# Transformer layers with attention and routed experts over four 512-token sequences

A Trainium2 kernel in raw Bass, and a series of changes to it. Each change is traced through the code, then its result is given.

The kernel keeps the 2048 token rows in `X` and adds each attention and expert result to it. `Queues` collects one instruction list per engine in a single tracing pass; each compute engine has a counting semaphore, each DMA group has its own, and an instruction waits for the tokens it is given, which earlier ones returned. `attention` walks 64 heads: `stack` loads operands by DMA, TensorE forms scores into PSUM banks, ScalarE writes exponentials into slots, and `value_matmuls` multiplies them by `Vs` a group of four heads later. In layers 2 and 3 `advance` spins the `experts` generator beside it, which scatters token rows to DRAM by expert, runs shared and routed tiles with weights in `RB`, and gathers the results back. Between the layer 2 and layer 3 experts, `load_w3` refills `RB`.

## The inputs

The reference program's inputs, by name, type and shape:

~~~text
L0_attn_x: float32 [4, 512, 128]
L0_attn_Wq: float32 [128, 128]
L0_attn_Wk: float32 [128, 128]
L0_attn_Wv: float32 [128, 128]
L0_attn_Wo: float32 [128, 128]
L0_attn_W_down_kv: float32 [128, 32]
L0_attn_W_up_k: float32 [32, 128]
L0_attn_W_up_v: float32 [32, 128]
L0_ffn_U1: float32 [128, 32]
L0_ffn_V1: float32 [32, 512]
L0_ffn_b1: float32 [512]
L0_ffn_U2: float32 [512, 32]
L0_ffn_V2: float32 [32, 128]
L0_ffn_b2: float32 [128]
L1_attn_u: float32 [128]
L1_attn_W: float32 [384, 128]
L1_attn_b: float32 [384]
L1_attn_gamma: float32 [128]
L1_attn_beta: float32 [128]
L1_ffn_w_gate: float32 [352, 128]
L1_ffn_w_up: float32 [352, 128]
L1_ffn_w_down: float32 [128, 352]
L2_attn_basis_q: float32 [32, 128]
L2_attn_phase_q: float32 [128, 32]
L2_attn_amp_q: float32 [128, 32]
L2_attn_basis_k: float32 [32, 128]
L2_attn_phase_k: float32 [128, 32]
L2_attn_amp_k: float32 [128, 32]
L2_attn_basis_v: float32 [32, 128]
L2_attn_phase_v: float32 [128, 32]
L2_attn_amp_v: float32 [128, 32]
L2_attn_basis_o: float32 [32, 128]
L2_attn_phase_o: float32 [128, 32]
L2_attn_amp_o: float32 [128, 32]
L2_ffn_router_w: float32 [128, 32]
L2_ffn_w_gate: float32 [32, 128, 96]
L2_ffn_w_up: float32 [32, 128, 96]
L2_ffn_w_down: float32 [32, 96, 128]
L2_ffn_sh_gate: float32 [128, 256]
L2_ffn_sh_up: float32 [128, 256]
L2_ffn_sh_down: float32 [256, 128]
L2_ffn_sh_gate_w: float32 [128, 1]
L3_attn_wq: float32 [128, 128]
L3_attn_bq: float32 [128]
L3_attn_wk: float32 [128, 128]
L3_attn_bk: float32 [128]
L3_attn_wv: float32 [128, 128]
L3_attn_bv: float32 [128]
L3_attn_wo: float32 [128, 128]
L3_attn_bo: float32 [128]
L3_attn_rot_cos: float32 [512, 4]
L3_attn_rot_sin: float32 [512, 4]
L3_ffn_Wg: float32 [128, 16]
L3_ffn_W1: float32 [16, 128, 256]
L3_ffn_b1: float32 [16, 256]
L3_ffn_W11: float32 [16, 128, 256]
L3_ffn_b11: float32 [16, 256]
L3_ffn_W2: float32 [16, 256, 128]
L3_ffn_b2: float32 [16, 128]
L3_ffn_Ws1: float32 [128, 512]
L3_ffn_bs1: float32 [512]
L3_ffn_Ws11: float32 [128, 512]
L3_ffn_bs11: float32 [512]
L3_ffn_Ws2: float32 [512, 128]
L3_ffn_bs2: float32 [128]
~~~

## The kernel

This version passes the check below. Parts that the changes do not touch are left out, as marked.

~~~python
import numpy as np
from contextlib import ExitStack
import concourse.bass as bass
from concourse import mybir
F32 = mybir.dt.float32
BF16 = mybir.dt.bfloat16
I32 = mybir.dt.int32
ALU = mybir.AluOpType
ACT = mybir.ActivationFunctionType
AX = mybir.AxisListType
NB, S, D = 4, 512, 128
NT = NB * S // 128
H, DH = 16, 8
C0 = 10000.0
MAGIC = 12582912.0
NEG = -3.0e38
CH2 = 26
CH3 = 36
class Queues:
    def __init__(self, nc, ctx):
        self.nc, self.ctx = nc, ctx
        self.names = ("pe", "dve", "act", "pool", "sp")
        self.sem = {n: ctx.enter_context(nc.semaphore("q_" + n)) for n in self.names}
        self.count = {n: 0 for n in self.names}
        self.todo = {n: [] for n in self.names}
        self.seen = {n: {} for n in self.names}
# ... lines 27 to 45 left out
    def _put(self, en, fn, deps, inc):
        waits = self._waits(en, deps)
        def go(e):
            for sem, val in waits:
                e.wait_ge(sem, val)
            ins = fn(e)
            if inc is not None:
                ins.then_inc(*inc)
        self.todo[en].append(go)
    def call(self, en, fn, *deps):
        self.wait_only(en, *deps)
        self.todo[en].append(fn)
    def last(self, en):
        return (en, self.sem[en], self.count[en]) if self.count[en] else None
    def op(self, en, fn, *deps):
        self.count[en] += 1
        self._put(en, fn, deps, (self.sem[en], 1))
        return (en, self.sem[en], self.count[en])
    def quiet(self, en, fn, *deps):
        self._put(en, fn, deps, None)
    def group(self, name):
        return [name, self.ctx.enter_context(self.nc.semaphore("d_" + name)), 0]
    def dma(self, en, grp, out, in_, *deps, **kw):
        grp[2] += 16
        self._put(en, lambda e: e.dma_start(out, in_, **kw), deps, (grp[1], 16))
        return (grp[0], grp[1], grp[2])
    def wait_only(self, en, *deps):
        waits = self._waits(en, deps)
        def go(e):
            for sem, val in waits:
                e.wait_ge(sem, val)
        self.todo[en].append(go)
    def run(self, block):
        @block.tensor
        def _(e):
            for f in self.todo["pe"]:
                f(e)
        @block.vector
        def _(e):
            for f in self.todo["dve"]:
                f(e)
        @block.scalar
        def _(e):
            for f in self.todo["act"]:
                f(e)
        @block.gpsimd
        def _(e):
            for f in self.todo["pool"]:
                f(e)
        @block.sync
        def _(e):
            for f in self.todo["sp"]:
                f(e)
def program(nc, T, out):
    with ExitStack() as ctx:
        build(nc, ctx, T, out)
def build(nc, ctx, T, out):
    q = Queues(nc, ctx)
    def sb(name, shape, dt=F32):
        return ctx.enter_context(nc.sbuf_tensor(name, shape, dt))
    def dve(fn, *deps, chain=True):
        return q.op("dve", fn, *deps, q.last("dve") if chain else None)
    def act(fn, *deps, chain=True):
        return q.op("act", fn, *deps, q.last("act") if chain else None)
    def pool(fn, *deps, chain=True):
        return q.op("pool", fn, *deps, q.last("pool") if chain else None)
    def pe(fn, *deps):
        return q.op("pe", fn, *deps)
    def peq(fn, *deps):
        q.quiet("pe", fn, *deps)
    def mm(o, l, r, st=True, sp=True):
        return lambda e: e.matmul(o, l, r, start=st, stop=sp)
    def copy(en, o, i, *deps, chain=True):
        if en == "act":
            return act(lambda e: e.copy(o, i), *deps, chain=chain)
        if en == "pool":
            return pool(lambda e: e.tensor_copy(o, i), *deps, chain=chain)
        return dve(lambda e: e.tensor_copy(o, i), *deps, chain=chain)
    def tt(o, a, b, op, *deps, chain=True):
        return dve(lambda e: e.tensor_tensor(o, a, b, op), *deps, chain=chain)
    def ts(o, a, s1, s2, op0, op1, *deps, chain=True):
        if op1 is None:
            return dve(lambda e: e.tensor_scalar(o, a, s1, None, op0), *deps, chain=chain)
        return dve(lambda e: e.tensor_scalar(o, a, s1, s2, op0, op1), *deps, chain=chain)
    def stt(o, a, s, b, op0, op1, *deps, chain=True):
        return dve(lambda e: e.scalar_tensor_tensor(out=o, in0=a, scalar=s, in1=b, op0=op0, op1=op1),
                   *deps, chain=chain)
    def actf(o, i, f, *deps, chain=True, **kw):
        return act(lambda e: e.activation(o, i, f, **kw), *deps, chain=chain)
    X = sb("X", [128, NT, D])
    XN = sb("XN", [128, NT, D])
    XT = sb("XT", [128, NB * S])
    YT = XN[:, :, :].rearrange("p n d -> p (n d)")
    RA = sb("RA", [128, 22528])
    RB = sb("RB", [128, 13824])
    PR = [RA[:, 12288 + 2048 * i:12288 + 2048 * i + 2048].rearrange("p (a k) -> p a k", a=4) for i in range(5)]
# ... lines 142 to 146 left out
    QK = sb("QK", [128, 2, 512])
# ... lines 148 to 153 left out
    R = sb("R", [128, 512])
# ... lines 155 to 169 left out
    PS = ctx.enter_context(nc.psum_tensor("PS", [128, 8, 512], F32))
# ... lines 171 to 202 left out
    Y = RB[:, 2048:4096].rearrange("p (u j k) -> p u j k", u=2, j=2)
# ... lines 204 to 210 left out
    d_ones = nc.dram_tensor("d_ones", (3, 4, 512), BF16, kind="Internal").ap()
    t_ones = q.dma("sp", q.group("ones"), d_ones.rearrange("c h t -> (c h t)").rearrange("(p k) -> p k", p=128), oneb[:, 0:48], t_on1)
    NT2, NT3 = 96, 48
    xd = [nc.dram_tensor(f"xd{i}", (n * 128, 128), F32, kind="Internal").ap() for i, n in enumerate((NT2, NT3))]
    yd = [nc.dram_tensor(f"yd{i}", (n * 128, 128), F32, kind="Internal").ap() for i, n in enumerate((NT2, NT3))]
# ... lines 216 to 222 left out
    def stats(src, deps):
        for n in range(NT):
            dve(lambda e, n=n: e.bn_stats(st[:, n, :], src[:, n, :]), deps, chain=False)
        t = q.last("dve")
        for n in range(NT):
            dve(lambda e, n=n: e.bn_aggr(mv[:, n, :], st[:, n, :]), t, chain=False)
        t = ts(sd[:, :], mv[:, :, 1], 1e-5, None, ALU.add, None)
        t = act(lambda e: e.sqrt(sd[:, :], sd[:, :]), t)
        return dve(lambda e: e.reciprocal(rs[:, :], sd[:, :]), t)
    def norm(src, dst, deps):
        t = stats(src, deps)
        toks = []
        for n in range(NT):
            toks.append(ts(dst[:, n, :], src[:, n, :], mv[:, n, 0:1], rs[:, n:n + 1], ALU.subtract, ALU.mult, t, chain=False))
        return toks
    def transpose4(bk, srcs, deps):
        for j, s in enumerate(srcs):
            fn = lambda e, j=j, s=s: e.transpose(bank[bk][0:s.shape[-1], j * 128:j * 128 + s.shape[0]], s, ident[0:s.shape[0], 0:s.shape[0]])
            if j == len(srcs) - 1:
                t = pe(fn, deps, free[bk], t_c)
            else:
                peq(fn, deps, free[bk], t_c)
        return t
    def to_features(src, dst, toks, more=None):
        res = []
        for i in range(4):
            bk = 4 + i
            t = transpose4(bk, [src[:, 4 * i + j, :] for j in range(4)], toks[4 * i:4 * i + 4])
            t = copy("act" if i % 2 else "dve", dst[:, 512 * i:512 * i + 512], bank[bk], t, more, chain=False)
            free[bk] = [t]
            res.append(t)
        return res
    xl = [[] for _ in range(NT)]
    def back_to_x(b, src, dep, bk):
        t = transpose4(bk, [src[:, 128 * j:128 * j + 128] for j in range(4)], [dep])
        xv = X[:, 4 * b:4 * b + 4, :].rearrange("p n d -> p (n d)")
        t2 = tt(xv, bank[bk], xv, ALU.add, t, xl[4 * b:4 * b + 4])
        free[bk] = [t2]
        for j in range(4):
            xl[4 * b + j] = [t2]
        return t, t2
    scr = [nc.dram_tensor(f"scr{i}", (128, 3, 2, 512), BF16, kind="Internal").ap() for i in range(8)]
    scr3 = [nc.dram_tensor(f"scr3{i}", (8, 3, 2, 16, 16, 32), BF16, kind="Internal").ap() for i in range(4)]
    def split_to_dram(layer, b, toks):
        g1 = q.group(f"s{layer * 4 + b}")
        en = pool if layer == 0 else dve
# ... lines 269 to 279 left out
    g_stk = [q.group(f"k{i}") for i in range(4)]
    def stack(layer, n, t_w, wait_buf):
        b, u = n // 4, n % 4
        g2 = g_stk[u]
        for c in range(9):
            for w in range(2):
                part = c // 3 if w == 0 else c % 3
                if layer < 2:
                    src = scr[layer * 4 + b][32 * u:32 * u + 32, part, w, :].rearrange("(h d) t -> d h t", d=8)
                else:
                    src = scr3[b][:, part, w, 4 * u:4 * u + 4, :, :].rearrange("d h g t -> d h (g t)")
                t_r = q.dma("sp", g2, stk[8 * c:8 * c + 8, u, w, :, :], src, t_w, wait_buf)
        if layer:
            t_r = q.dma("sp", g2, stk[72:75, u, 1, :, :], d_ones, t_ones, wait_buf)
        return t_r
    def spin(g):
        try:
            next(g)
            return True
        except StopIteration:
            return False
    def value_group(st, b, hg, finish):
        t1 = copy("act", OT4[:, :], bank[st["pvb"]], st["pv"], st.get("ot4"), chain=False)
        free[st["pvb"]] = [t1]
# ... lines 304 to 317 left out
        st["otok"] = t
        if st["layer"] < 3:
            t = copy("act", OTf[:, :], bank[7], t, st.get("otf"), chain=False)
        else:
            t = copy("act", OTf[:, :].rearrange("p (t g) -> p g t", g=16), bank[7].rearrange("p (g t) -> p g t", g=16), t, st.get("otf"), chain=False)
        free[7] = [t]
        yield
        for x in finish(b, t, st):
            yield
    turns = [0]
    def turn():
        turns[0] = 6 - turns[0]
        return turns[0]
    def attention(layer, prep, finish, begin, rate=0.0, moe=None):
        st = {"layer": layer, "pvb": 6 if layer == 0 else 7, "otok": t_zero, "otf": t_tri}
        st_free = {}
        slot_free = [[begin] for _ in range(6)]
        pt_slot = [RB[:, 4096 + 2048 * i:4096 + 2048 * i + 2048].rearrange("p (a k) -> p a k", a=4) for i in range(4)] + PR[3:5]
        p_free = [[begin] for _ in range(3)]
        y_free = [None, None]
        nm_free = {}
        running, loading = [], []
        written = {}
        ready = {}
        vready = {}
        exp_t, evac_t, m_ready = {}, {}, {}
        total = 64
        lidx = 0 if layer == 0 else layer - 1
        def unit(n):
            return (n // 4) % 4, n % 4
        def value_matmuls(k, kt):
            if k < 4 or k % 4 or k > total:
                return
            g = k // 4 - 1
            b = g // 4
            for j in range(4):
                n = 4 * g + j
                fn = mm(bank[st["pvb"]][32 * j:32 * j + 32, :], Vs[:, b % 2, kt, 9 * (n % 16):9 * (n % 16) + 32], slots(n)[:, kt, :], kt == 0, kt == 3)
                if kt == 3 and j == 3:
                    t = pe(fn, evac_t[n], vready[b], free[st["pvb"]])
                else:
                    peq(fn, evac_t[n], vready[b], free[st["pvb"]])
            if kt < 3:
                return
            st["pv"] = t
            st[("v", b % 2)] = t
            running.insert(0, value_group(st, b, g % 4, finish))
            for j in range(4):
                slot_free[(k - 4 + j) % nslot] = [t]
# ... lines 367 to 402 left out
        def exps0(n, u):
            pb, nb = n % 3, n % 4
            for j in range(2):
                qt = 2 * u + j
                t4 = actf(PR[pb][:, qt, :], Y[:, u, j, :], ACT.Exp, st[("y", u)], p_free[pb], chain=False, bias=nm[:, nb, qt:qt + 1])
            exp_t.setdefault(n, []).append(t4)
            y_free[u] = t4
            nm_free[(nb, u)] = t4
        def turn0(n, u):
            pb = n % 3
            sl = pt_slot[n % 6]
            for kt in (2 * u, 2 * u + 1):
# ... lines 415 to 423 left out
                evac_t.setdefault(n, []).append(t)
            p_free[pb] = [q.last("pe")]
        def stage0(n, k):
            for u in range(2):
                if n < total:
                    scores0(n, u)
                if 0 <= k < total:
                    turn0(k, u)
                if n < total:
                    exps0(n, u)
                for kt in (2 * u, 2 * u + 1):
                    value_matmuls(k, kt)
        def rowmax(n, qt):
            u, h = unit(n)
            g = n // 4
            bk = turn()
            t = pe(mm(bank[bk], stk[0:72, u, 0, h, 128 * qt:128 * qt + 128], stk[0:72, u, 1, h, :]), ready[n // 4], free[bk])
            c = 4 * (n % 4) + qt
            t = dve(lambda e: e.tensor_reduce(nmx[:, g % 3, c:c + 1], bank[bk], AX.X, ALU.max, negate=True),
                    t, nm_free.get(g % 3), chain=False)
            free[bk] = [t]
            st["nm"] = t
            if n % 4 == 3 and qt == 3:
                loading.append(maxima(g))
        def weights(n, kt):
            u, h = unit(n)
            bk = 1 + 4 * (kt % 2)
            t = pe(mm(bank[bk], stk[0:75, u, 1, h, 128 * kt:128 * kt + 128], stk[0:75, u, 0, h, :]), m_ready[n // 4], free[bk])
            t = actf(PR[n % 5][:, kt, :], bank[bk], ACT.Exp, t, slot_free[n % 5], chain=False)
            free[bk] = [t]
            evac_t.setdefault(n, []).append(t)
            st_free[n // 4] = q.last("pe")
        def stage2(n, k):
            for i in range(4):
                if n < total:
                    rowmax(n, i)
                if 0 <= k < total:
                    weights(k, i)
                value_matmuls(k, i)
                advance(rate)
        def advance(n):
            st["credit"] += n
            while st["credit"] >= 1.0:
                st["credit"] -= 1.0
                for m in moe:
                    spin(m)
        def load(b):
            old = st.get("tw")
            for x in prep(b, st):
                if st.get("tw") is not old:
                    written[b] = st["tw"]
                    while st["n"] < 16 * (b - 1) + lag:
                        yield
                yield
            written[b] = st["tw"]
            vready[b] = st["tv"]
        lag = 2 if layer == 0 else 6
        nslot = 6 if layer == 0 else 5
        slots = (lambda n: pt_slot[n % 6]) if layer == 0 else (lambda n: PR[n % 5])
        st["credit"] = 0.0
        st["n"] = 0
        for x in load(0):
            pass
        ready[0] = stack(lidx, 0, written[0], list(begin))
        yield
        for n in range(total + lag + 2):
            k = n - lag
            st["n"] = n
            if n < total:
                if n % 16 == 1 and n // 16 + 1 < 4:
                    loading.append(load(n // 16 + 1))
                u = n // 4 + 1
                if n % 4 == 0 and u < 16:
                    ready[u] = stack(lidx, u, written[u // 4], [st_free.get(u - 4), begin])
            (stage0 if layer == 0 else stage2)(n, k)
            for gs in (running, loading):
                for g in list(gs):
                    if not spin(g):
                        gs.remove(g)
        while running:
            for g in list(running):
                if not spin(g):
                    running.remove(g)
        for m in moe or ():
            while spin(m):
                pass
    tn = norm(X, XN, [t_x])
    xt = to_features(XN, XT, tn)
    t_wkv = tt(W4[:, 1, :], W4[:, 1, :], W4[:, 2, :], ALU.add, t_c)
    def bs(b):
        return slice(512 * b, 512 * b + 512)
    Hb = PR[0]
    small = R
    th = None
    tprev = None
    for b in range(4):
        t = pe(mm(bank[0][0:32, :], U1, XT[:, bs(b)]), xt[b], t_w0, free[0])
        tp = copy("dve", R[0:32, :], bank[0][0:32, :], t, tprev)
        free[0] = [tp]
# ... lines 523 to 569 left out
    def finish0(b, dep, state):
        t = pe(mm(bank[7], W4[:, 3, :], OTf[:, :]), dep, free[7])
        state["otf"] = t
        t = tt(fin[:, :], bank[7], YT[:, bs(b)], ALU.add, t, state.get("fin"))
        free[7] = [t]
        yield
        t, t2 = back_to_x(b, fin, t, 7)
        state["fin"] = t
        xdone.append(t2)
# ... lines 579 to 615 left out
    XM = RA[:, 16640:18688].rearrange("p (n d) -> p n d", n=16)
# ... lines 617 to 632 left out
    SC = RA[:, 16400:16432].rearrange("p (u k) -> p u k", u=2)
# ... lines 634 to 750 left out
    TWO_PI = 2.0 * np.pi
# ... lines 752 to 776 left out
    resT = R[0:96, :]
    def prep2(b, st):
        buf, w_v = b % 2, st.get(("v", b % 2))
        t = pe(mm(bank[7][0:96, :], baT2[:, 0:96], XT[:, bs(b)]), xt[b], t_wt2, free[7])
# ... lines 781 to 799 left out
    x2 = []
    def finish2(b, dep, state):
        t = pe(mm(bank[7][0:32, :], baT2[:, 96:128], OTf[:, :]), dep, free[7])
        state["otf"] = t
        t = copy("dve", lat, bank[7][0:32, :], t, state.get("lat"))
        free[7] = [t]
        yield
        t = pe(mm(bank[7], woT2[:, :], lat), t, free[7])
        state["lat"] = t
        t = copy("act", fin[:, :], bank[7], t, state.get("fin"))
        free[7] = [t]
        yield
        t, t2 = back_to_x(b, fin, t, 7)
        state["fin"] = t
        x2.append(t2)
    begin2, beside2 = [pe1, act1, dve1], []
    att2 = attention(2, prep2, finish2, begin2, 2.44, beside2)
    next(att2)
    IDX = RA[:, 8192:8256].bitcast(I32).rearrange("p (n j) -> p n j", j=4)
    WJ = RA[:, 8256:8320].rearrange("p (n j) -> p n j", j=4)
    TE = RA[0:1, 8320:8416].bitcast(I32)
    SG = RA[:, 8416:8432]
    XG = RA[:, 8448:9216].rearrange("p (u t k) -> p u t k", u=3, t=2)
    XGT = RA[:, 9216:9472].rearrange("p (u k) -> p u k", u=2)
    HB = RA[:, 9472:9984].rearrange("p (u k) -> p u k", u=2)
    HT = RA[:, 9984:10496].rearrange("p (u c k) -> p u c k", u=2, c=2)
    YO = RA[:, 10496:10880].rearrange("p (u k) -> p u k", u=3)
    BI = RA[0:54, 10880:11136].bitcast(BF16)
    SELB = RA[0:54, 11136:12288].bitcast(BF16)
    LG = RA[:, 12288:14336]
    VS = RA[:, 14848:15360]
    EQ = RA[:, 15360:15872]
    MB = RA[:, 15872:16128].bitcast(BF16)
    MC = RA[:, 16128:16416].bitcast(BF16)
    CN = RA[:, 16416:16544].rearrange("p (u e) -> p u e", u=4)
    CM = RA[0:1, 16640:19712]
    V8 = RA[:, 19712:19840].rearrange("p (n e) -> p n e", n=16)
    def routing(ne, k, w, ncol, ntile, wdeps, xt, prior):
        L = LG[:, 0:16 * 40].rearrange("p (n e) -> p n e", n=16)
        E = LG[:, 640:640 + 16 * 36].rearrange("p (n e) -> p n e", n=16)
        M = LG[:, 1280:1280 + 16 * 40].rearrange("p (n e) -> p n e", n=16)
# ... lines 841 to 888 left out
        cm = CM[:, 0:ntile * ne].rearrange("p (i e) -> p i e", e=ne)
        tt(cm, irow[0:1, 0:ntile].unsqueeze(2).broadcast_to([1, ntile, ne]), inc[0:1, :].unsqueeze(1).broadcast_to([1, ntile, ne]), ALU.is_ge)
        dve(lambda e: e.tensor_reduce(EQ[0:1, 0:ntile], cm, AX.X, ALU.add))
        ts(EQ[0:1, 0:ntile], EQ[0:1, 0:ntile], float(ne - 1), None, ALU.min, None)
        t_te = copy("dve", TE[:, 0:ntile], EQ[0:1, 0:ntile])
        ev = E[:, :, 0:ne]
        tt(ev, ev, m3, ALU.mult, t_e)
        dve(lambda e: e.tensor_reduce(sd[:, :], ev, AX.X, ALU.add))
        dve(lambda e: e.reciprocal(rs[:, :], sd[:, :]))
        tt(ev, ev, rs[:, :].unsqueeze(2).broadcast_to([128, 16, ne]), ALU.mult)
        eq = EQ[:, 0:16 * ne].rearrange("p (n e) -> p n e", e=ne)
        for j in range(k):
            tt(eq, vs, V8[:, :, j:j + 1].broadcast_to([128, 16, ne]), ALU.is_equal)
            tt(eq, eq, ev, ALU.mult)
            dve(lambda e, j=j: e.tensor_reduce(WJ[:, :, j], eq, AX.X, ALU.add))
        t = ts(WJ[:, :, 0:k], WJ[:, :, 0:k], 0.5, None, ALU.mult, None)
        return [t_ix, t_te, t]
    beg3 = [pe1, act1, dve1, t_wt2, t_wt2b]
    g_w3a = q.group("w3a")
    for i, n in enumerate("qkvo"):
        q.dma("sp", g_w3a, W4[:, i, :], T["L3_attn_w" + n], beg3)
    brow = row1[:, 0:512]
    for i, n in enumerate("qkv"):
        q.dma("sp", g_w3a, brow[:, 128 * i:128 * i + 128], T["L3_attn_b" + n].rearrange("(p c) -> p c", p=1))
    wg3 = wsm[:, 64:80]
    q.dma("sp", g_w3a, wg3, T["L3_ffn_Wg"], beg3)
    BFt = RA[0:18, 19840:20352]
    BPt = RA[0:18, 20352:21120].bitcast(BF16).rearrange("p (c k) -> p c k", c=3)
    SLt = RA[0:54, 21120:21888]
    g_b3 = q.group("b3")
    for c, n in enumerate(("1", "11")):
        q.dma("sp", g_b3, BFt[0:16, 256 * c:256 * c + 256], T["L3_ffn_b" + n], beg3)
        q.dma("sp", g_b3, BFt[16:18, 256 * c:256 * c + 256], T["L3_ffn_bs" + n].rearrange("(s i) -> s i", s=2), beg3)
    t_sl = None
    for i in range(3):
        t = q.dma("sp", g_b3, SLt, T["k_sel3"][:, 768 * i:768 * i + 768], beg3, t_sl)
        t_sl = pool(lambda e, i=i: e.tensor_copy(SELB[:, 768 * i:768 * i + 768], SLt[:, :]), t)
    t_b3 = t
    t = pool(lambda e: e.tensor_copy(BPt[:, 0, :], BFt[:, :]), t_b3)
    t = pool(lambda e: e.tensor_tensor(BFt[:, :], BFt[:, :], BPt[:, 0, :], ALU.subtract), t)
    t = pool(lambda e: e.tensor_copy(BPt[:, 1, :], BFt[:, :]), t)
    t = pool(lambda e: e.tensor_tensor(BPt[:, 2, :], BFt[:, :], BPt[:, 1, :], ALU.subtract), t)
    B2 = W5[0:54, 2, 0:64].bitcast(BF16)
    g_bu = q.group("bu")
    BFu = RA[0:18, 22272:22400]
    BPu = RA[0:18, 21888:22080].bitcast(BF16).rearrange("p (c k) -> p c k", c=3)
    q.dma("sp", g_bu, BFu[0:16, :], T["L3_ffn_b2"], beg3)
    q.dma("sp", g_bu, BFu[16:17, :], T["L3_ffn_bs2"].rearrange("(p c) -> p c", p=1), beg3)
    t_b2 = q.dma("sp", g_bu, BFu[17:18, :], T["L3_attn_bo"].rearrange("(p c) -> p c", p=1), beg3)
    t2 = pool(lambda e: e.tensor_tensor(BFu, BFu, BFu, ALU.add), t_b2)
    t2 = pool(lambda e: e.tensor_copy(BPu[:, 0, :], BFu), t2)
    t2 = pool(lambda e: e.tensor_tensor(BFu, BFu, BPu[:, 0, :], ALU.subtract), t2)
    t2 = pool(lambda e: e.tensor_copy(BPu[:, 1, :], BFu), t2)
    t2 = pool(lambda e: e.tensor_tensor(BPu[:, 2, :], BFu, BPu[:, 1, :], ALU.subtract), t2)
    d_b2 = nc.dram_tensor("d_b2", (3, 18, 128), BF16, kind="Internal").ap()
    g_b2 = q.group("b2")
    t2 = q.dma("sp", g_b2, d_b2.rearrange("c e k -> e c k"), BPu, t2)
    t_b2 = q.dma("sp", g_b2, B2, d_b2.rearrange("c e k -> (c e) k"), t2, beg3)
    d_b3 = nc.dram_tensor("d_b3", (3, 18, 512), BF16, kind="Internal").ap()
    g_b3b = q.group("b3b")
    t = q.dma("sp", g_b3b, d_b3.rearrange("c e k -> e c k"), BPt[:, :, :], t)
    t_b3 = q.dma("sp", g_b3b, BI, d_b3.rearrange("c e k -> (c e) k"), t)
    rc, rsn = bsm[:, 20:24], bsm[:, 24:28]
    q.dma("sp", g_w3a, rc, T["L3_attn_rot_cos"][511:512, :].broadcast_to([128, 4]))
    t_w3a = q.dma("sp", g_w3a, rsn, T["L3_attn_rot_sin"][511:512, :].broadcast_to([128, 4]))
    g_sc = q.group("sc")
    g_xg = [q.group(f"xg{i}") for i in range(3)]
    g_yo = [q.group(f"yo{i}") for i in range(3)]
    g_ga = [q.group(f"ga{i}") for i in range(6)]
    def scatter(d, n, j, *deps):
        g_sc[2] += 16
        q._put("pool", lambda e: e.indirect_dma_start(d, bass.IndirectOffsetOnAxis(ap=IDX[:, n, j:j + 1], axis=0), XN[:, n, :], None),
               deps, (g_sc[1], 16))
        return (g_sc[0], g_sc[1], g_sc[2])
    def gather(g, o, d, n, j, *deps):
        g[2] += 16
        q._put("pool", lambda e: e.indirect_dma_start(o, None, d, bass.IndirectOffsetOnAxis(ap=IDX[:, n, j:j + 1], axis=0)),
               deps, (g[1], 16))
        return (g[0], g[1], g[2])
    def experts(lx, k, ntile, nexp, ff, dn0, shared, gate, bias, t_r, deps, after, slow):
        t_ix, t_te, t_wj = t_r
        nsh = len(shared)
        items = shared + list(range(ntile))
        xg_free, xgt_free, hb_free, ht_free, yo_free = [None] * 3, [None] * 2, [None] * 2, [None] * 2, [None] * 3
        xg_t, xgt_t, hb_t, vals = {}, {}, {}, {}
        sc = [(n, j) for n in range(16) for j in range(k)]
        t_sc = [None]
        stores = []
        def rows(r):
            if r < ntile:
                u = r // 2 % 3
                xg_t[r] = xg_t[r + 1] = q.dma("sp", g_xg[u], XG[:, u, :, :], xd[lx][128 * r:128 * r + 256, :].rearrange("(t p) d -> p t d", p=128), t_sc[0], xg_free[u])
        def turned(i):
            if i >= len(items) or i < nsh:
                return
            r = i - nsh
            u = r // 2 % 3
            def offsets(e):
                v = nc.values_load(TE[0:1, r:r + 1], engines=[mybir.EngineType.PE], min_val=0, max_val=nexp - 1,
                                   skip_runtime_bounds_check_because="a count of experts, cut to the last one on the chip")
                vals[i] = (e.snap(v * (2 * ff)), e.snap(v * (128 * ((ff + 127) // 128)) + dn0), e.snap(v * 128) if bias is not None else None)
            q.call("pe", offsets, t_te)
            t = pe(lambda e: e.transpose(bank[2][:, 0:128], XG[:, u, r % 2, :], ident[:, :]), xg_t[r], free[2])
            xg_free[u] = t
            xgt_t[i] = copy("act", XGT[:, i % 2, :], bank[2][:, 0:128], t, xgt_free[i % 2], chain=False)
            free[2] = [xgt_t[i]]
        def hidden(i):
            if i >= len(items):
                return
            bk = 3 + i % 2
            if i < nsh:
                n, wgu, f, be = items[i][0], items[i][1], items[i][2], items[i][4]
                lhs = XT[:, 128 * n:128 * n + 128]
                t = pe(mm(bank[bk][:, 0:2 * f], lhs, wgu, True, bias is None), deps, free[bk])
                if bias is not None:
                    t = pe(mm(bank[bk][:, 0:2 * f], SELB[:, 128 * be:128 * be + 128], BI[:, :], False, True))
            else:
                f = ff
                lhs = XGT[:, i % 2, :]
                t = pe(lambda e: e.matmul(bank[bk][:, 0:2 * f], lhs, RB[:, bass.ds(vals[i][0], 2 * f)], start=True, stop=bias is None),
                       deps, xgt_t[i], free[bk])
                if bias is not None:
                    t = pe(lambda e: e.matmul(bank[bk][:, 0:2 * f], SELB[:, bass.ds(vals[i][2], 128)], BI[:, :], start=False, stop=True))
                xgt_free[i % 2] = t
            h = HB[:, i % 2, 0:f]
            hb_t[i] = [t, actf(h, bank[bk][:, 0:f], ACT.Tanh, t, hb_free[i % 2], chain=False, scale=0.5)]
        def gated(i):
            if i >= len(items):
                return
            bk = 3 + i % 2
            f = items[i][2] if i < nsh else ff
            h = HB[:, i % 2, 0:f]
            t = hb_t[i]
            t2 = stt(h, h, 1.0, bank[bk][:, 0:f], ALU.add, ALU.mult, t, chain=False)
            t2 = tt(h, h, bank[bk][:, f:2 * f], ALU.mult, t2, chain=False)
            free[bk] = [t[1], t2]
            hb_t[i] = t2
        def hturned(i):
            f = items[i][2] if i < nsh else ff
            m = min(f, 128)
            for c in range(0, f, 128):
                fn = lambda e, c=c: e.transpose(bank[2][0:m, c:c + 128], HB[:, i % 2, c:c + m], ident[:, :])
                t = pe(fn, hb_t[i], free[2])
            hb_free[i % 2] = t
            nc_ = (f + 127) // 128
            t = copy("act", HT[0:m, i % 2, 0:nc_, :], bank[2][0:m, 0:128 * nc_].rearrange("p (c k) -> p c k", k=128), t, ht_free[i % 2], chain=False)
            free[2] = [t]
            hb_t[i] = t
        def down(i):
            f = items[i][2] if i < nsh else ff
            m = min(f, 128)
            nc_ = (f + 127) // 128
            o = bank[3 + i % 2][:, 0:128]
            if bias is not None:
                if i < nsh:
                    fn = mm(o, SELB[:, 128 * items[i][4]:128 * items[i][4] + 128], B2, True, False)
                else:
                    fn = lambda e: e.matmul(o, SELB[:, bass.ds(vals[i][2], 128)], B2, start=True, stop=False)
                peq(fn, free[3 + i % 2])
            for c in range(nc_):
                first = c == 0 and bias is None
                if i < nsh:
                    fn = mm(o, HT[0:m, i % 2, c, :], items[i][3][c], first, c == nc_ - 1)
                else:
                    def fn(e, c=c, first=first):
                        return e.matmul(o, HT[0:m, i % 2, c, :], RB[0:m, bass.ds(vals[i][1] + 128 * c, 128)], start=first, stop=c == nc_ - 1)
                t = pe(fn, hb_t[i], free[3 + i % 2])
            ht_free[i % 2] = t
            if i < nsh:
                n = items[i][0]
                t = stt(X[:, n, :], bank[3 + i % 2][:, 0:128], gate(n), X[:, n, :], ALU.mult, ALU.add, t, xl[n], chain=False)
                xl[n] = [t]
            else:
                r = i - nsh
                t = copy("dve", YO[:, i % 3, :], bank[3 + i % 2][:, 0:128], t, yo_free[i % 3], chain=False)
                yo_free[i % 3] = q.dma("sp", g_yo[i % 3], yd[lx][128 * r:128 * r + 128, :], YO[:, i % 3, :], t)
            free[3 + i % 2] = [t]
        hidden(0)
        yield
        gated(0)
        yield
        for i in range(len(items)):
            left = nsh - 5 - i
            for _ in range(-(-len(sc) // left) if left > 0 else len(sc)):
                t_sc[0] = scatter(xd[lx], *sc.pop(0), t_ix, t_zero, deps)
            r = i - nsh + 4
            if r >= 0 and r % 2 == 0:
                rows(r)
            hturned(i)
            yield
            for _ in range(slow if i < nsh - 4 else 0):
                yield
            hidden(i + 1)
            yield
            gated(i + 1)
            turned(i + 2)
            yield
            down(i)
            yield
        t_done = q.last("pe")
        for _ in range(10):
            yield
        bufs = [XG[:, i, 0, :] for i in range(3)] + [YO[:, i, :] for i in range(3)]
        buf_free = [[xg_free, yo_free]] * 6
        pairs = [(n, j) for n in range(16) for j in range(k)]
        got = []
        for i in range(len(pairs) + 6):
            if i >= 6:
                n, j = pairs[i - 6]
                u = i % 6
                t = stt(X[:, n, :], bufs[u], WJ[:, n, j:j + 1], X[:, n, :], ALU.mult, ALU.add, got[i - 6], t_wj, xl[n], chain=False)
                xl[n] = [t]
                buf_free[u] = t
            if i == len(pairs):
                after(t_done)
            if i < len(pairs):
                got.append(gather(g_ga[i % 6], bufs[i % 6], yd[lx], *pairs[i], buf_free[i % 6]))
            yield
            yield
    w3gu = RB[:, 0:9216].rearrange("p (e i) -> p e i", e=18)
    w3d = RB[:, 9216:13824].rearrange("p (c k) -> p c k", k=128)
    g_w3 = q.group("w3")
    w3_t = []
    def load_w3(t):
        for i, (n, shn) in enumerate((("W1", "Ws1"), ("W11", "Ws11"))):
            q.dma("sp", g_w3, w3gu[:, 16:18, 256 * i:256 * i + 256], T["L3_ffn_" + shn].rearrange("h (s i) -> h s i", s=2), t)
            q.dma("sp", g_w3, w3gu[:, 0:16, 256 * i:256 * i + 256], T["L3_ffn_" + n].rearrange("e h i -> h e i"), t)
        q.dma("sp", g_w3, w3d[:, 32:36, :], T["L3_ffn_Ws2"].rearrange("(c p) h -> p c h", p=128), t)
        w3_t.append(q.dma("sp", g_w3, w3d[:, 0:32, :], T["L3_ffn_W2"].rearrange("e i h -> (e i) h").rearrange("(c p) h -> p c h", p=128), t))
    for n in range(16):
        xl[n] = [tn[n]]
    t_r = routing(32, 4, rw, 33, NT2, [t_w2a], xt, [pe1])
    shared2 = [(n, s2gu, 256, [s2d[:, c, :] for c in range(2)], None) for n in range(16)]
    moe2 = experts(0, 4, NT2, 32, 96, 6656, shared2, lambda n: SG[:, n:n + 1], None, t_r, [t_w2, xt, tn], lambda t: load_w3(t), 3)
    begin2.extend(q.last(n) for n in ("pe", "dve", "act", "pool"))
    beside2.append(moe2)
    for _ in att2:
        pass
    pe2 = q.last("pe")
    pe2b, act2b, dve2b = q.last("pe"), q.last("act"), q.last("dve")
    tn = norm(X, XN, [xl])
    xt = to_features(XN, XT, tn)
    wT3 = wT[:, 256:512].rearrange("p (c k) -> p c k", c=2)
    wr3 = wT[:, 0:256].rearrange("p (c k) -> p c k", c=2)
# ... lines 1133 to 1154 left out
    t_wr = rope(br3, brow[:, 0:256], 1)
    def prep3(b, st):
        buf, w_v = b % 2, st.get(("v", b % 2))
        t1 = None
        for w in range(2):
            peq(mm(bank[7], wr3[:, w, :], XT[:, bs(b)], True, False), xt[b], t_wr, t_on, free[7])
            t = pe(mm(bank[7], br3[:, 128 * w:128 * w + 128], ones[:, :], False, True))
            sc = 1.0 / float(np.float32(np.sqrt(8))) if w == 0 else 1.0
            t1 = act(lambda e, w=w, sc=sc: e.mul(QK[:, w, :], bank[7], sc), t, st.get("qk"))
            free[7] = [t1]
            yield
# ... lines 1166 to 1168 left out
        for j in range(4):
            peq(mm(bank[7][:, 128 * j:128 * j + 128], XT[:, 512 * b + 128 * j:512 * b + 128 * j + 128], wT3[:, 0, :], True, False), free[7])
            t = pe(mm(bank[7][:, 128 * j:128 * j + 128], ones[:, 0:128], brow[:, 256:384], False, True))
        v7 = bank[7].rearrange("p (a k g d) -> p a k g d", a=4, k=4, g=4)
        vo = V9[:, buf, :, :, :].rearrange("p k (a r) s -> p a k r s", r=4)
        first = True
        for r in range(4):
            for g in range(4):
                tv = copy("dve" if r % 2 else "act", vo[32 * g:32 * g + 32, :, :, r, 0:8], v7[32 * r:32 * r + 32, :, :, g, :], t, w_v, chain=False)
        free[7] = [q.last("dve"), q.last("act")]
        st["tv"] = [q.last("dve"), q.last("act")]
    x3 = []
    def finish3(b, dep, state):
        t = pe(mm(bank[7], wT3[:, 1, :], OTf[:, :]), dep, free[7])
        state["otf"] = t
        t = copy("act", fin[:, :], bank[7], t, state.get("fin"))
        free[7] = [t]
        yield
        t, t2 = back_to_x(b, fin, t, 7)
        state["fin"] = t
        x3.append(t2)
    begin3, beside3 = [pe2b, act2b, dve2b], []
    att3 = attention(3, prep3, finish3, begin3, 1.5, beside3)
    next(att3)
    for n in range(16):
        xl[n] = [tn[n]]
    t_r = routing(16, 2, wg3, 16, NT3, [t_w3a], xt, [pe2b, t_sl])
    shared3 = [(n, w3gu[:, 16 + s_, :], 256, [w3d[:, 32 + 2 * s_ + c, :] for c in range(2)], 16 + s_) for n in range(16) for s_ in range(2)]
    moe3 = experts(1, 2, NT3, 16, 256, 9216, shared3, lambda n: 0.5, True, t_r, [w3_t, t_b3, t_b2, t_sl, xt, tn], lambda t: None, 0)
    begin3.extend(q.last(n) for n in ("pe", "dve", "act", "pool"))
    beside3.append(moe3)
    for _ in att3:
        pass
    return store(q, nc, ctx, out, X, [xl])
def store(q, nc, ctx, out, X, deps):
    g = q.group("out")
    t = q.dma("sp", g, out.rearrange("b s d -> (b s) d").rearrange("(n p) d -> p n d", p=128), X[:, :, :], deps)
    q.wait_only("sp", t)
    block = ctx.enter_context(nc.Block())
    q.run(block)
_INS = ['L0_attn_x', 'L0_attn_Wq', 'L0_attn_Wk', 'L0_attn_Wv', 'L0_attn_Wo', 'L0_attn_W_down_kv', 'L0_attn_W_up_k',
# ... lines 1210 to 1214 left out
        'L2_ffn_sh_up', 'L2_ffn_sh_down', 'L2_ffn_sh_gate_w', 'L3_attn_wq', 'L3_attn_bq', 'L3_attn_wk', 'L3_attn_bk',
        'L3_attn_wv', 'L3_attn_bv', 'L3_attn_wo', 'L3_attn_bo', 'L3_attn_rot_cos', 'L3_attn_rot_sin', 'L3_ffn_Wg',
        'L3_ffn_W1', 'L3_ffn_b1', 'L3_ffn_W11', 'L3_ffn_b11', 'L3_ffn_W2', 'L3_ffn_b2', 'L3_ffn_Ws1', 'L3_ffn_bs1',
        'L3_ffn_Ws11', 'L3_ffn_bs11', 'L3_ffn_Ws2', 'L3_ffn_bs2']
def constants():
    i = np.arange(S, dtype=np.float32)
    decay = np.exp(np.float32(-0.01 * 0.01) * np.abs(i[:, None] - i[None, :])).astype(np.float32)
    sel3 = (np.arange(18 * 128)[None, :] // 128 == np.arange(54)[:, None] % 18).astype(np.float32)
    tri = np.triu(np.ones((128, 128), np.float32), 1)
    iota = np.arange(96, dtype=np.float32)[None, :]
    return {"k_ident": np.eye(128, dtype=np.float32), "k_decay": decay, "k_tri": tri, "k_iota": iota, "k_sel3": sel3}
def kernel(**inputs):
# ... lines 1227 to 1232 left out
    for name in _INS:
        a = _np.ascontiguousarray(inputs[name])
        arrays[f"in_{name}"] = a
        args[name] = nc.dram_tensor(f"in_{name}", a.shape, _mybir.dt.from_np(a.dtype), kind="ExternalInput").ap()
    for name, a in constants().items():
        arrays[name] = a
        args[name] = nc.dram_tensor(name, a.shape, _mybir.dt.from_np(a.dtype), kind="ExternalInput").ap()
    o = nc.dram_tensor("out_0", (NB, S, D), _mybir.dt.float32, kind="ExternalOutput").ap()
# ... lines 1241 to 1244 left out
~~~

## The check

Each version is built for the chip and then run in the instruction-level simulator with its race detector on. The run must end, and the outputs must be finite and agree with the reference within bounds. A version can fail by a data race (a PSUM bank conflict among them), a semaphore race, a deadlock, NaN or inf, wrong values, a read of memory that it has not written, or a refusal by the build. The simulator fills memory that was never written with NaN and refuses most reads of bytes that still belong to an earlier tile.

## Change 1, to the kernel above

~~~diff
--- before.py
+++ after.py
@@ -1085,9 +1085,7 @@
             yield
             down(i)
             yield
-        t_done = q.last("pe")
-        for _ in range(10):
-            yield
+        after(q.last("pe"))
         bufs = [XG[:, i, 0, :] for i in range(3)] + [YO[:, i, :] for i in range(3)]
         buf_free = [[xg_free, yo_free]] * 6
         pairs = [(n, j) for n in range(16) for j in range(k)]
@@ -1099,8 +1097,6 @@
                 t = stt(X[:, n, :], bufs[u], WJ[:, n, j:j + 1], X[:, n, :], ALU.mult, ALU.add, got[i - 6], t_wj, xl[n], chain=False)
                 xl[n] = [t]
                 buf_free[u] = t
-            if i == len(pairs):
-                after(t_done)
             if i < len(pairs):
                 got.append(gather(g_ga[i % 6], bufs[i % 6], yd[lx], *pairs[i], buf_free[i % 6]))
             yield
~~~

The change calls `after(q.last("pe"))` as soon as the loop over `items` ends, where it used to run after the gathers had been issued. Two things are to be checked: whether the token passed to `load_w3` covers every matmul that reads the earlier weights in `RB`, and whether the `sp` queue, holding `load_w3`'s waits ahead of later `stack` loads, closes no cycle of waits.

`hidden` and `down` are where the expert loop reads its weights: shared ones through `items[i]`, routed ones through `bass.ds` slices of `RB`. All 112 items of layer 2 are put before `after(q.last("pe"))`, the point at which `t_done` was read. Matmuls complete in program order (the Trainium skill, "TensorE: Matmul & The Clock Gate"), so this count covers them, `peq` ones included. The gathers and their `stt` use `bufs`, `WJ` and `X`, and layer 2 keeps its exponentials in `PR`, part of `RA`. No weight read lies past the token.

The generator yields 2 + 112 · 4 + 12 · 3 = 486 times first, and `stage2` spins it 4 · 2.44 = 9.76 times per `n`. The six DMAs therefore enter `sp` at `n` = 49, ahead of the `stack` loads of 52 and 56. `_put` computes its waits at once, from tokens of instructions put earlier. `down(111)` needs nothing queued behind `load_w3`, and `rowmax(56, 0)`, which needs the load of 52, stands behind it on `pe`. The earliest-put unfinished instruction can always proceed, so no cycle closes.

Verdict: it passes the check.

Result: the version passed the check.

## Change 2, to the kernel above

~~~diff
--- before.py
+++ after.py
@@ -328,11 +328,13 @@
     def turn():
         turns[0] = 6 - turns[0]
         return turns[0]
-    def attention(layer, prep, finish, begin, rate=0.0, moe=None):
+    def attention(layer, prep, finish, begin, rate=0.0, moe=None, p6=None, p6_free=None):
         st = {"layer": layer, "pvb": 6 if layer == 0 else 7, "otok": t_zero, "otf": t_tri}
         st_free = {}
         slot_free = [[begin] for _ in range(6)]
         pt_slot = [RB[:, 4096 + 2048 * i:4096 + 2048 * i + 2048].rearrange("p (a k) -> p a k", a=4) for i in range(4)] + PR[3:5]
+        p_slot = PR + [p6]
+        slot_free[5] = [begin, p6_free]
         p_free = [[begin] for _ in range(3)]
         y_free = [None, None]
         nm_free = {}
@@ -449,7 +451,7 @@
             u, h = unit(n)
             bk = 1 + 4 * (kt % 2)
             t = pe(mm(bank[bk], stk[0:75, u, 1, h, 128 * kt:128 * kt + 128], stk[0:75, u, 0, h, :]), m_ready[n // 4], free[bk])
-            t = actf(PR[n % 5][:, kt, :], bank[bk], ACT.Exp, t, slot_free[n % 5], chain=False)
+            t = actf(p_slot[n % 6][:, kt, :], bank[bk], ACT.Exp, t, slot_free[n % 6], chain=False)
             free[bk] = [t]
             evac_t.setdefault(n, []).append(t)
             st_free[n // 4] = q.last("pe")
@@ -478,8 +480,8 @@
             written[b] = st["tw"]
             vready[b] = st["tv"]
         lag = 2 if layer == 0 else 6
-        nslot = 6 if layer == 0 else 5
-        slots = (lambda n: pt_slot[n % 6]) if layer == 0 else (lambda n: PR[n % 5])
+        nslot = 6
+        slots = (lambda n: pt_slot[n % 6]) if layer == 0 else (lambda n: p_slot[n % 6])
         st["credit"] = 0.0
         st["n"] = 0
         for x in load(0):
@@ -813,7 +815,7 @@
         state["fin"] = t
         x2.append(t2)
     begin2, beside2 = [pe1, act1, dve1], []
-    att2 = attention(2, prep2, finish2, begin2, 2.44, beside2)
+    att2 = attention(2, prep2, finish2, begin2, 2.44, beside2, RB[:, 11008:13056].rearrange("p (a k) -> p a k", a=4))
     next(att2)
     IDX = RA[:, 8192:8256].bitcast(I32).rearrange("p (n j) -> p n j", j=4)
     WJ = RA[:, 8256:8320].rearrange("p (n j) -> p n j", j=4)
@@ -965,19 +967,21 @@
         q._put("pool", lambda e: e.indirect_dma_start(o, None, d, bass.IndirectOffsetOnAxis(ap=IDX[:, n, j:j + 1], axis=0)),
                deps, (g[1], 16))
         return (g[0], g[1], g[2])
-    def experts(lx, k, ntile, nexp, ff, dn0, shared, gate, bias, t_r, deps, after, slow):
+    def experts(lx, k, ntile, nexp, ff, dn0, shared, gate, bias, t_r, deps, after, slow, spare=None):
         t_ix, t_te, t_wj = t_r
         nsh = len(shared)
         items = shared + list(range(ntile))
         xg_free, xgt_free, hb_free, ht_free, yo_free = [None] * 3, [None] * 2, [None] * 2, [None] * 2, [None] * 3
         xg_t, xgt_t, hb_t, vals = {}, {}, {}, {}
-        sc = [(n, j) for n in range(16) for j in range(k)]
-        t_sc = [None]
-        stores = []
+        for n in range(16):
+            for j in range(k):
+                t_sc = scatter(xd[lx], n, j, t_ix, t_zero, deps)
+        if spare is not None:
+            spare.append(t_sc)
         def rows(r):
             if r < ntile:
                 u = r // 2 % 3
-                xg_t[r] = xg_t[r + 1] = q.dma("sp", g_xg[u], XG[:, u, :, :], xd[lx][128 * r:128 * r + 256, :].rearrange("(t p) d -> p t d", p=128), t_sc[0], xg_free[u])
+                xg_t[r] = xg_t[r + 1] = q.dma("sp", g_xg[u], XG[:, u, :, :], xd[lx][128 * r:128 * r + 256, :].rearrange("(t p) d -> p t d", p=128), t_sc, xg_free[u])
         def turned(i):
             if i >= len(items) or i < nsh:
                 return
@@ -1068,9 +1072,6 @@
         gated(0)
         yield
         for i in range(len(items)):
-            left = nsh - 5 - i
-            for _ in range(-(-len(sc) // left) if left > 0 else len(sc)):
-                t_sc[0] = scatter(xd[lx], *sc.pop(0), t_ix, t_zero, deps)
             r = i - nsh + 4
             if r >= 0 and r % 2 == 0:
                 rows(r)
@@ -1187,14 +1188,15 @@
         t, t2 = back_to_x(b, fin, t, 7)
         state["fin"] = t
         x3.append(t2)
+    spare3 = []
     begin3, beside3 = [pe2b, act2b, dve2b], []
-    att3 = attention(3, prep3, finish3, begin3, 1.5, beside3)
+    att3 = attention(3, prep3, finish3, begin3, 1.5, beside3, XN[:, :, :].rearrange("p (a n) d -> p a (n d)", a=4), spare3)
     next(att3)
     for n in range(16):
         xl[n] = [tn[n]]
     t_r = routing(16, 2, wg3, 16, NT3, [t_w3a], xt, [pe2b, t_sl])
     shared3 = [(n, w3gu[:, 16 + s_, :], 256, [w3d[:, 32 + 2 * s_ + c, :] for c in range(2)], 16 + s_) for n in range(16) for s_ in range(2)]
-    moe3 = experts(1, 2, NT3, 16, 256, 9216, shared3, lambda n: 0.5, True, t_r, [w3_t, t_b3, t_b2, t_sl, xt, tn], lambda t: None, 0)
+    moe3 = experts(1, 2, NT3, 16, 256, 9216, shared3, lambda n: 0.5, True, t_r, [w3_t, t_b3, t_b2, t_sl, xt, tn], lambda t: None, 0, spare3)
     begin3.extend(q.last(n) for n in ("pe", "dve", "act", "pool"))
     beside3.append(moe3)
     for _ in att3:
~~~

The change gives attention layers 2 and 3 a sixth exponential slot, in `RB` and in `XN`, and issues all scatters before the expert loop. Two things are to be checked: whether every use of `RB[:, 11008:13056]` as `p_slot[5]` is ordered against the DMAs of `load_w3`, and whether the token in `spare3` covers every scatter's read of `XN` before `weights` writes there.

`p_slot[5]` of layer 2 is `RB[:, 11008:13056]`, and `load_w3` fills `w3d[:, 0:32, :]`, columns 9216 to 13311 of `RB`, waiting for `t_done`. The expert generator yields 486 times before `t_done` and 138 more before `after(t_done)`. At 4 · 2.44 = 9.76 spins per `n` these fall at `n` = 49 and 64.

With `lag` 6, `value_matmuls` reads head 47 (47 % 6 = 5) at `n` = 54. On `sp` the `stack` call of `n` = 56 waits for `st_free.get(11)`, the count of `weights(47, 3)` at `n` = 53. Neither wait reaches the matmuls of `n` = 54, so the load may overwrite exponentials still being read: a data race. A second fault is that head 59's Exp writes the slot at `n` = 65 without a wait on `g_w3`; it is put after the load, which already conflicts.

In layer 3 the first spin puts all 32 scatters. The `g_sc` count is cumulative, (64 + 32) · 16 = 1536, so `spare3` covers every read of `XN` before head 5 is written at `n` = 11.

Verdict: it fails with a data race.

Result: the version failed with a data race.

~~~text
RaceCondition: Single-core race (core 0)
WRITE(RB) without proper synchronization with prior op READ(RB) which is PE instruction #3086, but this WRITE is only synchronized with PE instructions through #3080.
Prior Instruction I-5873 :  PE Matmult wait:S[q_act]>=1702 out=[dt.float32@PS_set+396800:[[4096, 32], [1, 512]]] in=[dt.float32@RB_set+11008:[[13824, 128], [1, 512]], dt.float32@Vs_set+135:[[1344, 128], [1, 32]]] start_tensor_calc=True stop_tensor_calc=False tile_size=(128, 32) tile_position=(0, 96) 
[cut]
~~~

## Change 3, on top of change 1

~~~diff
--- before.py
+++ after.py
@@ -914,15 +914,15 @@
     q.dma("sp", g_w3a, wg3, T["L3_ffn_Wg"], beg3)
     BFt = RA[0:18, 19840:20352]
     BPt = RA[0:18, 20352:21120].bitcast(BF16).rearrange("p (c k) -> p c k", c=3)
-    SLt = RA[0:54, 21120:21888]
+    SLt = RA[0:54, 21120:22272]
     g_b3 = q.group("b3")
     for c, n in enumerate(("1", "11")):
         q.dma("sp", g_b3, BFt[0:16, 256 * c:256 * c + 256], T["L3_ffn_b" + n], beg3)
         q.dma("sp", g_b3, BFt[16:18, 256 * c:256 * c + 256], T["L3_ffn_bs" + n].rearrange("(s i) -> s i", s=2), beg3)
     t_sl = None
-    for i in range(3):
-        t = q.dma("sp", g_b3, SLt, T["k_sel3"][:, 768 * i:768 * i + 768], beg3, t_sl)
-        t_sl = pool(lambda e, i=i: e.tensor_copy(SELB[:, 768 * i:768 * i + 768], SLt[:, :]), t)
+    for i in range(2):
+        t = q.dma("sp", g_b3, SLt, T["k_sel3"][:, 1152 * i:1152 * i + 1152], beg3, t_sl)
+        t_sl = pool(lambda e, i=i: e.tensor_copy(SELB[:, 1152 * i:1152 * i + 1152], SLt[:, :]), t)
     t_b3 = t
     t = pool(lambda e: e.tensor_copy(BPt[:, 0, :], BFt[:, :]), t_b3)
     t = pool(lambda e: e.tensor_tensor(BFt[:, :], BFt[:, :], BPt[:, 0, :], ALU.subtract), t)
~~~

The change widens `SLt` to 1152 columns and loads `k_sel3` into `SELB` in two pieces where there were three. Two things are to be checked: whether `BPu`, whose columns now lie inside `SLt`, is written only after the last copy out of `SLt`, and whether the two pieces fill `SELB` exactly while `SLt` stays clear of `BFu`.

`pool` chains by default: each instruction waits for `q.last("pool")`. After the second copy out of `SLt` come four instructions on `BFt` and `BPt`, the doubling of `BFu`, and then `tensor_copy(BPu[:, 0, :], BFu)`. Six semaphore waits thus lie between the last read of `SLt` and the first write of `BPu`, so GPSIMD cores cannot overlap the two. The second load into `SLt` waits for the first copy, and the second copy waits for that load: `g_b3` stands at 4 · 16 + 16 = 80 after the first piece and at 96 after the second. No write into `SLt` is outstanding when `BPu` is written.

`k_sel3` has 18 · 128 = 2304 columns on 54 rows. `SELB` has 12288 − 11136 = 1152 fp32 columns, which is 2304 in bf16, and the pieces write 0:1152 and 1152:2304. `SLt` holds 22272 − 21120 = 1152 fp32 columns. It starts where `BPt` ends and stops at 22272, the first column of `BFu`. The experts still depend on `t_sl`, now the second copy's token.

Verdict: it passes the check.

Result: the version passed the check.

## Change 4, to the kernel above

This one passes the check and is taken as given; a later change starts from it.

~~~diff
--- before.py
+++ after.py
@@ -472,25 +472,21 @@
             for x in prep(b, st):
                 if st.get("tw") is not old:
                     written[b] = st["tw"]
-                    while st["n"] < 16 * (b - 1) + lag:
-                        yield
                 yield
             written[b] = st["tw"]
             vready[b] = st["tv"]
-        lag = 2 if layer == 0 else 6
+        lag = 2 if layer == 0 else 8
         nslot = 6 if layer == 0 else 5
         slots = (lambda n: pt_slot[n % 6]) if layer == 0 else (lambda n: PR[n % 5])
         st["credit"] = 0.0
-        st["n"] = 0
         for x in load(0):
             pass
         ready[0] = stack(lidx, 0, written[0], list(begin))
         yield
         for n in range(total + lag + 2):
             k = n - lag
-            st["n"] = n
             if n < total:
-                if n % 16 == 1 and n // 16 + 1 < 4:
+                if n % 16 == max(1, lag - 2) and n // 16 + 1 < 4:
                     loading.append(load(n // 16 + 1))
                 u = n // 4 + 1
                 if n % 4 == 0 and u < 16:
~~~

## Change 5, on top of change 3

~~~diff
--- before.py
+++ after.py
@@ -929,12 +929,11 @@
     t = pool(lambda e: e.tensor_copy(BPt[:, 1, :], BFt[:, :]), t)
     t = pool(lambda e: e.tensor_tensor(BPt[:, 2, :], BFt[:, :], BPt[:, 1, :], ALU.subtract), t)
     B2 = W5[0:54, 2, 0:64].bitcast(BF16)
-    g_bu = q.group("bu")
     BFu = RA[0:18, 22272:22400]
-    BPu = RA[0:18, 21888:22080].bitcast(BF16).rearrange("p (c k) -> p c k", c=3)
-    q.dma("sp", g_bu, BFu[0:16, :], T["L3_ffn_b2"], beg3)
-    q.dma("sp", g_bu, BFu[16:17, :], T["L3_ffn_bs2"].rearrange("(p c) -> p c", p=1), beg3)
-    t_b2 = q.dma("sp", g_bu, BFu[17:18, :], T["L3_attn_bo"].rearrange("(p c) -> p c", p=1), beg3)
+    BPu = RA[0:18, 19456:19648].bitcast(BF16).rearrange("p (c k) -> p c k", c=3)
+    q.dma("sp", g_b3, BFu[0:16, :], T["L3_ffn_b2"], beg3)
+    q.dma("sp", g_b3, BFu[16:17, :], T["L3_ffn_bs2"].rearrange("(p c) -> p c", p=1), beg3)
+    t_b2 = q.dma("sp", g_b3, BFu[17:18, :], T["L3_attn_bo"].rearrange("(p c) -> p c", p=1), beg3)
     t2 = pool(lambda e: e.tensor_tensor(BFu, BFu, BFu, ALU.add), t_b2)
     t2 = pool(lambda e: e.tensor_copy(BPu[:, 0, :], BFu), t2)
     t2 = pool(lambda e: e.tensor_tensor(BFu, BFu, BPu[:, 0, :], ALU.subtract), t2)
~~~

The change moves the three `BFu` loads from semaphore group `g_bu` to `g_b3` and places `BPu` at `RA[0:18, 19456:19648]`. Two things are to be checked: whether each wait on `g_b3` can be met only by the DMAs it stands for, the last `SLt` load included, and whether all accesses to `BPu` are ordered against `routing`'s writes of `CM`.

`g_b3` counts four `BFt` loads, 64, then the `SLt` pieces, 80 and 96; the `BFu` loads now raise it to 112, 128 and 144. The first copy waits for 80. The second piece, and all behind it on `sp`, is held until that copy is done, so 80 has one meaning. The second copy waits for 96. The `BFu` loads carry only `beg3`, already met on `sp`, and are issued while the second piece is in flight. A DMA runs on up to 16 engines that finish independently, each adding to the semaphore (the Trainium skill, "DMA: Bandwidth & Descriptors"), so the 16 above 80 can come partly from `BFu`. The wait may pass with part of `SLt` stale: a semaphore race.

`BPu` now takes columns 19456 to 19647, on partition 0 inside `CM`, which layer 2's `routing` fills with 96 · 32 = 3072 columns. The call passes `[t_w2a]`, `xt` and `[pe1]`, and the `BPu` writes wait for `pool`'s chain and loads behind `beg3`. That leaves a second fault, a data race. On `pool` the wait for 96 stands ahead of every `BPu` write, so it is met first.

Verdict: it fails with a semaphore race.

Result: the version failed with a semaphore race.

~~~text
SemaphoreRace: Pool (I-23101) waits for semaphore $125 d_b3 >= 96, which can be met by SP (I-24250) (incremented it to 96) and also by SP (I-24253) (incremented it to 144): on hardware the wait may pass after either.
~~~

## Change 6, on top of change 4

~~~diff
--- before.py
+++ after.py
@@ -1081,9 +1081,7 @@
             yield
             down(i)
             yield
-        t_done = q.last("pe")
-        for _ in range(10):
-            yield
+        after(q.last("pe"))
         bufs = [XG[:, i, 0, :] for i in range(3)] + [YO[:, i, :] for i in range(3)]
         buf_free = [[xg_free, yo_free]] * 6
         pairs = [(n, j) for n in range(16) for j in range(k)]
@@ -1095,8 +1093,6 @@
                 t = stt(X[:, n, :], bufs[u], WJ[:, n, j:j + 1], X[:, n, :], ALU.mult, ALU.add, got[i - 6], t_wj, xl[n], chain=False)
                 xl[n] = [t]
                 buf_free[u] = t
-            if i == len(pairs):
-                after(t_done)
             if i < len(pairs):
                 got.append(gather(g_ga[i % 6], bufs[i % 6], yd[lx], *pairs[i], buf_free[i % 6]))
             yield
~~~

The change moves the call of `after`, now given `q.last("pe")`, from the gather loop's end to directly after the expert loop. Two things are to be checked: whether no access to the layer 2 weights in `RB` can come after the token on which `load_w3` waits, and whether the `stack` loads queued on `sp` behind `load_w3` can always be reached.

The expert loop puts `hidden` and `down` for 16 + 96 = 112 items, and these hold its weight reads: `items[i][1]` and `items[i][3][c]` for shared ones, `bass.ds` slices of `RB` for routed ones. `after(q.last("pe"))` follows the last `down`, where `t_done` took the same count. The final matmul of `down(111)` is counted, and matmuls complete in program order, so all earlier ones have finished reading. The gather phase uses `bufs`, `WJ` and `X`, and `value_matmuls` takes `PR[n % 5]`, columns of `RA`. Every weight read lies ahead of the token.

The six DMAs enter `sp` in spin 487, which at 9.76 spins per `n` is `n` = 49. Behind them come the `stack` calls of `n` = 52 and 56. The first waits for `st_free.get(10)`, set by `weights(43, 3)` at `n` = 51. `rowmax(56, 0)` needs its loads, and on `pe` it stands behind `down(111)`, whose `XG` loads are on `sp` ahead of `load_w3`. So `down(111)` finishes and releases the queue. `_put` takes waits only from tokens of instructions put earlier, so no circle can form.

Verdict: it passes the check.

Result: the version passed the check.

## Change 7, on top of change 3

~~~diff
--- before.py
+++ after.py
@@ -931,7 +931,7 @@
     B2 = W5[0:54, 2, 0:64].bitcast(BF16)
     g_bu = q.group("bu")
     BFu = RA[0:18, 22272:22400]
-    BPu = RA[0:18, 21888:22080].bitcast(BF16).rearrange("p (c k) -> p c k", c=3)
+    BPu = RA[0:18, 19456:19648].bitcast(BF16).rearrange("p (c k) -> p c k", c=3)
     q.dma("sp", g_bu, BFu[0:16, :], T["L3_ffn_b2"], beg3)
     q.dma("sp", g_bu, BFu[16:17, :], T["L3_ffn_bs2"].rearrange("(p c) -> p c", p=1), beg3)
     t_b2 = q.dma("sp", g_bu, BFu[17:18, :], T["L3_attn_bo"].rearrange("(p c) -> p c", p=1), beg3)
~~~

The change moves `BPu` from `RA[0:18, 21888:22080]` to `RA[0:18, 19456:19648]`. Two things are to be checked: whether the pool writes of `BPu` and the DMA that stores it to `d_b2` are ordered against `routing`'s writes of `CM`, which spans those columns on partition 0, and whether that DMA has read `BPu` before `weights` first writes `PR[3]`.

`CM` is `RA[0:1, 16640:19712]`, and layer 2's `routing` uses 96 · 32 = 3072 columns, all of it: DVE writes `cm` with `ALU.is_ge` and reads it with `tensor_reduce`. `BPu` takes columns 19456 to 19647, so on partition 0 the two share 192 columns. `tensor_copy(BPu[:, 0, :], BFu)` waits for the `pool` chain, whose loads wait for `beg3`; its DVE members `dve1` and `t_wt2` precede `routing`. The instructions on `cm` carry the DVE chain, and the call passes `[t_w2a]`, `xt` and `[pe1]`, no token of `pool` or `g_b2`. The copy into `BPu` can land while the reduce reads `cm`: a data race, which could spoil the expert numbers of the tiles held there on a chip too.

The load of `B2` makes `sp` wait for the store to `d_b2`. The `stack` call of `n` = 0 comes later on `sp`, and `rowmax(4, 0)` waits for its loads. `weights` first writes `PR[3]`, columns 18432 to 20479, for head 3 at `n` = 9, its matmul behind `rowmax(4, 0)` on `pe`. That place holds.

Verdict: it fails with a data race.

Result: the version failed with a data race.

~~~text
RaceCondition: Single-core race (core 0)
WRITE(RA) without proper synchronization with prior op READ(RA) which is DVE instruction #2445, but this WRITE is only synchronized with DVE instructions through #2358.
Prior Instruction I-14699 : DVE TensorReduce wait:S[q_dve]>=2188 out=[dt.float32@RA_set+15360:[[22528, 1], [1, 96]]] in=[dt.float32@RA_set+16640:[[22528, 1], [32, 96], [1, 32]]] op=AluOpType.add axis=AxisListType.X  update:S[q_dve]++1
Current Instruction I-23114 :  PL TensorCopy wait:S[q_pool]>=32 out=[dt.bfloat16@RA_set+38912:[[45056, 18], [1, 128]]] in=[dt.float32@RA_set+22272:[[22528, 18], [1, 128]]]  update:S[q_pool]++1
~~~
